# Perceiver layer: cross-attention, decayed self-attention, and a ternary-weight feed-forward block

A Trainium2 kernel in raw Bass, and a series of changes to it. Each change is traced through the code, then its result is given.

The kernel walks 14 context chunks of 896 rows by 16 heads, 224 units in all, keeping a running maximum, sum and accumulator per head. TensorE forms scores in `ps_s` and value products in `ps_u`, ScalarE takes exponentials, VectorE keeps the maxima and sums, and the sync queue loads context and transposes the probabilities into `pt`. Scaled queries, context and probabilities are split into fp16 high and low parts. A tail normalises each head, projects it, runs a decayed self-attention block and a feed-forward block with ternary weights, and stores one 128 by 512 result. Each engine has its own instruction stream, and counted semaphores order every buffer handed between them.

## The inputs

The reference program's inputs, by name, type and shape:

~~~text
x: float32 [1, 128, 512]
ctx_2048: float32 [1, 12544, 512]
L0_xattn_Wq: float32 [512, 2048]
L0_xattn_Wk: float32 [512, 2048]
L0_xattn_Wv: float32 [512, 2048]
L0_xattn_Wo: float32 [2048, 512]
L0_attn_log_decay: float32 [16]
L0_attn_Wq: float32 [512, 512]
L0_attn_Wk: float32 [512, 512]
L0_attn_Wv: float32 [512, 512]
L0_attn_Wo: float32 [512, 512]
L0_attn_Wg1: float32 [512, 32]
L0_attn_Wg2: float32 [32, 512]
L0_attn_norm_w: float32 [512]
L0_ffn_w1: float32 [2048, 512]
L0_ffn_b1: float32 [2048]
L0_ffn_ln_g: float32 [2048]
L0_ffn_ln_b: float32 [2048]
L0_ffn_w2: float32 [512, 2048]
L0_ffn_b2: float32 [512]
~~~

## The kernel

This version passes the check below.

~~~python
from contextlib import ExitStack
import concourse.bass as bass
from concourse import mybir
P = 128
D = 512
KC = D // P
H = 16
HD = 128
SKV = 12544
CT = 7
CW = CT * P
NCH = SKV // CW
NU = NCH * H
PIECES = H
CHW = KC * CW + CT * D
PW = CHW // PIECES
QW = 4 * PW
F = 2048
AH = 16
AHD = D // AH
WP = 16
LAG = 2
PREP = 12
ABS0 = PREP
W0 = ABS0 + 2 * WP + 13
FIN = NU - H
EPS = 1e-5
CTX_SCALE = 4.0
Q_SCALE = 16.0
P_SCALE = 2.0 ** 15
EXP_SCALE = float(HD) ** -0.5 / (CTX_SCALE * Q_SCALE)
BIG = 1e30
MAGIC = 1.5 * 2.0 ** 23
ALU = mybir.AluOpType
ACT = mybir.ActivationFunctionType
F32 = mybir.dt.float32
F16 = mybir.dt.float16
BF16 = mybir.dt.bfloat16
AX = mybir.AxisListType
ds = bass.ds
def perceiver_layer(nc, x_d, ctx_d, qk_d, vo_d, aw_d, wg1_d, wg2_d, w12_d, ld_d, normw_d, b1_d,
                    lng_d, lnb_d, b2_d, ident_d, diff_d, mask_d, out_d):
    es = ExitStack()
    with es:
        def sb(name, cols, dt=F32):
            return es.enter_context(nc.sbuf_tensor(name, [P, cols], dt))
        def pb(name, cols):
            return es.enter_context(nc.psum_tensor(name, [P, cols], F32))
        def sem(name):
            return es.enter_context(nc.semaphore(name))
        acc = sb("acc", H * D)
        qbuf = sb("qbuf", H * D)
        ctxbuf = sb("ctxbuf", 2 * CHW)
        raw = sb("raw", 2 * QW)
        prob = sb("prob", CW)
        pp = sb("pp", 2 * CW, F16)
        pt = sb("pt", 2 * 2 * CW, F16)
        tern = sb("tern", 2 * WP * D, BF16)
        wst = sb("wst", 2 * D)
        diff = sb("diff", P)
        mask = sb("mask", P)
        ident = sb("ident", P)
        identb = sb("identb", P, BF16)
        xin = sb("xin", D)
        x1 = sb("x1", D)
        x2 = sb("x2", D)
        wg1 = sb("wg1", KC * AHD)
        wg2 = sb("wg2", D)
        g1t = sb("g1t", P)
        ld = sb("ld", AH)
        nmax = sb("nmax", H + NU)
        lsum = sb("lsum", H + NU)
        rsum = sb("rsum", NU)
        alpha = sb("alpha", NU)
        mx = sb("mx", 4)
        rl = sb("rl", 1)
        wabs = sb("wabs", 2 * WP)
        wsc = sb("wsc", 8)
        st = sb("st", 64)
        ms = sb("ms", 4 * AH)
        q16 = qbuf[:, :].bitcast(F16)
        c16 = ctxbuf[:, :].bitcast(F16)
        QLO = H * D
        CPAR = 2 * CHW
        CLO = CHW
        NAT = KC * CW
        ring_qk = tern[:, :].bitcast(F32)
        SL = 2 * D
        ring_vo = ctxbuf
        aw_q = ctxbuf[:, 4 * SL:4 * SL + KC * D]
        aw_k, aw_v, aw_o = (ctxbuf[:, CHW + n * KC * D:CHW + (n + 1) * KC * D] for n in range(3))
        decay = raw[:, 0:AH * P]
        b1b = qbuf[:, 0:F]
        lngb = qbuf[:, F:2 * F]
        lnbb = qbuf[:, 2 * F:3 * F]
        b2b = qbuf[:, 3 * F:3 * F + D]
        nwb = qbuf[:, 3 * F + D:3 * F + 2 * D]
        xt = x2
        un = sb("un", D)
        ut = sb("ut", D)
        ot = sb("ot", P)
        qt = sb("qt", HD)
        mhalf = sb("mhalf", AH)
        def slot(k, n=1):
            return acc[:, k * D:(k + n) * D]
        def h_rows_t(n):
            return prob[:, n * D // 2:(n + 1) * D // 2].bitcast(BF16) if n < 3 else raw[:, 0:D // 2].bitcast(BF16)
        ps_s = pb("ps_s", 1024)
        ps_t = pb("ps_t", 1024)
        ps_u = pb("ps_u", 512)
        ps_a = pb("ps_a", 512)
        ps_b = pb("ps_b", 512)
        ps_c = pb("ps_c", 512)
        def h_turned(n):
            return (ps_t, ps_s)[n // 2][:, (n % 2) * D:(n % 2) * D + D // 2].bitcast(BF16)
        in_x = sem("in_x")
        in_const = sem("in_const")
        in_qk = [sem(f"in_qk{k}") for k in range(4)]
        in_vo = [sem(f"in_vo{k}") for k in range(4)]
        in_ctx0 = [sem(f"in_ctx0{k}") for k in range(4)]
        in_ctx = sem("in_ctx")
        sp_step = sem("sp_step")
        in_pt = sem("in_pt")
        in_w = [sem(f"in_w{k}") for k in range(2)]
        in_wq = [sem(f"in_wq{k}") for k in range(2)]
        in_aw = sem("in_aw")
        in_aw2 = [sem(f"in_aw2{n}") for n in range(3)]
        in_bc = sem("in_bc")
        zeroed = sem("zeroed")
        dve = sem("dve")
        lnx = sem("lnx")
        lna = sem("lna")
        ydone = sem("ydone")
        ytp = sem("ytp")
        ytc = sem("ytc")
        q_mm = sem("q_mm")
        q_cp = sem("q_cp")
        qk_mm = sem("qk_mm")
        q_hi = sem("q_hi")
        q_lo = sem("q_lo")
        dec_p = sem("dec_p")
        dec_e = sem("dec_e")
        dec_m = sem("dec_m")
        ctx_hi = sem("ctx_hi")
        ctx_lo = sem("ctx_lo")
        s_done = sem("s_done")
        mx_done = sem("mx_done")
        nm_done = sem("nm_done")
        exp_done = sem("exp_done")
        al_done = sem("al_done")
        hi_done = sem("hi_done")
        lo_done = sem("lo_done")
        u_done = sem("u_done")
        l_done = sem("l_done")
        acc_done = sem("acc_done")
        w_abs = sem("w_abs")
        w_sum = sem("w_sum")
        w_all = sem("w_all")
        w_step = sem("w_step")
        w_quant = sem("w_quant")
        rl_done = sem("rl_done")
        un_done = sem("un_done")
        ut_mm = sem("ut_mm")
        ut_cp = sem("ut_cp")
        o_mm = sem("o_mm")
        o_cp = sem("o_cp")
        out_mm = sem("out_mm")
        x1_done = sem("x1_done")
        x2_done = sem("x2_done")
        p_mm = sem("p_mm")
        a_exp = sem("a_exp")
        a_silu = sem("a_silu")
        g1_cp = sem("g1_cp")
        sc_mm = sem("sc_mm")
        sc_dec = sem("sc_dec")
        ao_mm = sem("ao_mm")
        ms_done = sem("ms_done")
        ms_r = sem("ms_r")
        an_done = sem("an_done")
        at_mm = sem("at_mm")
        at_cp = sem("at_cp")
        ap_mm = sem("ap_mm")
        f_sq = sem("f_sq")
        f_q = sem("f_q")
        f_tp = sem("f_tp")
        f_tc = sem("f_tc")
        h_mm = sem("h_mm")
        h_done = sem("h_done")
        h_exp = sem("h_exp")
        h_silu = sem("h_silu")
        h_gelu = sem("h_gelu")
        h_norm = sem("h_norm")
        h_sq = sem("h_sq")
        f2_q = sem("f2_q")
        f2_tp = sem("f2_tp")
        f2_tc = sem("f2_tc")
        f2_mm = sem("f2_mm")
        res = sem("res")
        stored = sem("stored")
        block = es.enter_context(nc.Block())
        @block.sync
        def _(sp):
            sp.dma_start(xin[:, :], x_d).then_inc(in_x, 16)
            sp.dma_start(ident[:, :], ident_d).then_inc(in_x, 16)
            for k in range(2):
                sp.dma_start(ring_qk[:, k * SL:(k + 1) * SL], qk_d[k]).then_inc(in_qk[k], 16)
            for k in range(2):
                sp.dma_start(raw[:, k * QW:(k + 1) * QW], ctx_d[k]).then_inc(in_ctx0[k], 16)
            for k in range(2, 4):
                sp.dma_start(ring_qk[:, k * SL:(k + 1) * SL], qk_d[k]).then_inc(in_qk[k], 16)
            for n in range(2, 4):
                sp.wait_ge(ctx_lo, 4 * (n - 1))
                sp.dma_start(raw[:, (n % 2) * QW:(n % 2 + 1) * QW], ctx_d[n]).then_inc(in_ctx0[n], 16)
            sp.dma_start(diff[:, :], diff_d).then_inc(in_const, 16)
            sp.dma_start(mask[:, :], mask_d).then_inc(in_const, 16)
            sp.dma_start(ld[:, :], ld_d.rearrange("(o n) -> o n", o=1).to_broadcast([P, AH])).then_inc(in_const, 16)
            sp.dma_start(wg1[:, :], wg1_d).then_inc(in_const, 16)
            sp.dma_start(wg2[0:AHD, :], wg2_d).then_inc(in_const, 16)
            for n in range(4, 6):
                sp.wait_ge(ctx_lo, 4 * (n - 1))
                if n > 4:
                    sp.wait_ge(in_ctx, 16)
                sp.dma_start(raw[:, (n % 2) * QW:(n % 2 + 1) * QW], ctx_d[n]).then_inc(in_ctx, 16)
            def prob_t(j, free=True):
                sp.wait_ge(lo_done, j + 1)
                sp.sem_inc(sp_step, 1)
                if free:
                    sp.wait_ge(u_done, j - 1)
                    sp.sem_inc(sp_step, 1)
                at = (j % 2) * 2 * CW
                sp.dma_start_transpose(pt[:, ds(at, 2 * CW)].rearrange("p (t q) -> p t q", q=P),
                                       pp[:, :]).then_inc(in_pt, 16)
            def load_ctx(i, k):
                sp.wait_ge(ctx_lo, i + PIECES + 1)
                sp.wait_ge(in_ctx, 4 * (i - 3) + 32)
                sp.dma_start(raw[:, k * QW:(k + 1) * QW], ctx_d[(i + 21) // 4]).then_inc(in_ctx, 16)
            prob_t(0, False)
            prob_t(1, False)
            for lo, hi in ((0, 7), (7, 11), (11, 25)):
                with sp.Fori(lo, hi) as g:
                    for k in range(8):
                        i = 8 * g + k
                        prob_t(i + LAG)
                        if k % 4 == 3:
                            load_ctx(i, k // 4)
                        if lo == 7:
                            n = i - (W0 - 1)
                            for q in range(2):
                                sp.wait_ge(in_w[q], 16 * (WP + 1))
                            sp.wait_ge(w_quant, n + (1 if k == 0 else 0))
                            sp.dma_start(wst[:, (k % 2) * D:(k % 2 + 1) * D], w12_d[n]).then_inc(in_wq[k % 2], 16)
            with sp.Fori(NU - 24, FIN) as i:
                prob_t(i + LAG)
            sp.wait_ge(u_done, FIN)
            for k in range(4):
                sp.dma_start(ring_vo[:, k * SL:(k + 1) * SL], vo_d[k]).then_inc(in_vo[k], 16)
            sp.dma_start(aw_q, aw_d[0]).then_inc(in_aw, 16)
            for i in range(FIN, FIN + LAG):
                prob_t(i + LAG)
            with sp.Fori(0, 3) as g:
                for k in range(4):
                    prob_t(4 * g + (FIN + 2 * LAG + k))
                    sp.wait_ge(out_mm, 4 * g + (k + 1))
                    sp.dma_start(ring_vo[:, k * SL:(k + 1) * SL], vo_d[4 * g + (k + 4)]).then_inc(in_vo[k], 16)
            sp.wait_ge(u_done, NU)
            for n, w in enumerate((aw_k, aw_v, aw_o)):
                sp.dma_start(w, aw_d[n + 1]).then_inc(in_aw2[n], 16)
            for dst, src, n in ((nwb, normw_d, D), (b1b, b1_d, F), (lngb, lng_d, F), (lnbb, lnb_d, F), (b2b, b2_d, D)):
                sp.dma_start(dst, src.rearrange("(o n) -> o n", o=1).to_broadcast([P, n])).then_inc(in_bc, 16)
            sp.wait_ge(res, 1)
            sp.dma_start(out_d, slot(15)).then_inc(stored, 16)
            sp.wait_ge(stored, 16)
        @block.gpsimd
        def _(pool):
            nc.gpsimd.memset(acc[:, :], 0.0).then_inc(acc_done, 1)
            nc.gpsimd.memset(nmax[:, 0:H], BIG).then_inc(zeroed, 1)
            nc.gpsimd.memset(mx[:, 1:2], 0.0).then_inc(q_lo, 1)
            nc.gpsimd.memset(lsum[:, 0:H], 0.0).then_inc(zeroed, 1)
            nc.gpsimd.memset(mhalf[:, :], -0.5).then_inc(zeroed, 1)
            pool.wait_ge(zeroed, 3)
            def rsqrt_guess(n, out, var, w):
                pool.wait_ge(lnx, n)
                nc.gpsimd.tensor_tensor(out, var, mhalf[:, 0:w], ALU.pow).then_inc(lna, 1)
            rsqrt_guess(1, st[:, 9:10], st[:, 8:9], 1)
            pool.wait_ge(w_sum, 1)
            nc.gpsimd.partition_all_reduce(wsc[:, 2:4], wsc[:, 0:2], P, bass.bass_isa.ReduceOp.add).then_inc(w_all, 1)
            rsqrt_guess(2, st[:, 9:10], st[:, 8:9], 1)
            rsqrt_guess(3, ms[:, 2 * AH:3 * AH], ms[:, AH:2 * AH], AH)
            for n in range(4, 8):
                k = 9 if n % 2 == 0 else 13
                rsqrt_guess(n, st[:, k:k + 1], st[:, k - 1:k], 1)
        @block.scalar
        def _(act):
            for k in range(2):
                act.dma_start(wst[:, k * D:(k + 1) * D], w12_d[k]).then_inc(in_w[k], 16)
            act.wait_ge(ytp, 1)
            nc.scalar.activation(xt[:, :], ps_t[:, 0:D], ACT.Copy).then_inc(ytc, 1)
            def q_copy(h):
                act.wait_ge(q_mm, h + 1)
                nc.scalar.activation(qt[:, :], ps_a[:, 0:HD], ACT.Copy).then_inc(q_cp, 1)
            def q_hi_part(h, k, load):
                act.wait_ge(qk_mm, h + 1)
                nc.scalar.activation(q16[:, ds(h * D, D)], ps_b[:, :], ACT.Copy, scale=Q_SCALE).then_inc(q_hi, 1)
                if load:
                    act.dma_start(ring_qk[:, k * SL:(k + 1) * SL], qk_d[h + 4]).then_inc(in_qk[k], 16)
            def exp_unit(u, first=False):
                act.wait_ge(nm_done, u + 1)
                if not first:
                    act.wait_ge(lo_done, u)
                nc.scalar.activation(prob[:, :], ps_s[:, 0:CW], ACT.Exp, bias=nmax[:, ds(u + H, 1)], scale=EXP_SCALE,
                                     accum_out=rsum[:, ds(u, 1)]).then_inc(exp_done, 1)
                nc.scalar.activation(alpha[:, ds(u, 1)], nmax[:, ds(u, 1)], ACT.Exp, bias=nmax[:, ds(u + H, 1)],
                                     scale=-1.0).then_inc(al_done, 1)
                act.wait_ge(exp_done, u + 1)
                if not first:
                    act.wait_ge(in_pt, 16 * u)
                nc.scalar.activation(pp[:, 0:CW], prob[:, :], ACT.Copy, scale=P_SCALE).then_inc(hi_done, 1)
            def split_hi(i):
                h = i % H
                act.wait_ge(in_ctx, 16 * (i // 4) + 16)
                nc.scalar.activation(c16[:, ds(((i // H + 1) % 2) * CPAR + h * PW, PW)],
                                     raw[:, ds((h % 8) * PW, PW)], ACT.Copy, scale=CTX_SCALE).then_inc(ctx_hi, 1)
            def main_unit(i):
                act.wait_ge(u_done, i)
                split_hi(i)
                exp_unit(i + LAG)
            for h in range(2):
                q_copy(h)
                q_hi_part(h, h, True)
            for n in range(4):
                act.wait_ge(in_ctx0[n], 16)
                nc.scalar.activation(c16[:, n * QW:(n + 1) * QW], raw[:, (n % 2) * QW:(n % 2 + 1) * QW], ACT.Copy,
                                     scale=CTX_SCALE).then_inc(ctx_hi, 4)
                if n == 1:
                    for h in range(2, 4):
                        q_copy(h)
                        q_hi_part(h, h, True)
            act.wait_ge(zeroed, 3)
            exp_unit(0, True)
            exp_unit(1)
            def prep_group(g, load):
                for k in range(4):
                    i = 4 * g + k
                    q_copy(i + 4)
                    exp_unit(i + LAG)
                    q_hi_part(i + 4, k, load)
                    split_hi(i)
            with act.Fori(0, 2) as g:
                prep_group(g, True)
            prep_group(2, False)
            with act.Fori(0, WP) as g:
                for k in range(2):
                    n = 2 * g + k
                    main_unit(n + ABS0)
                    act.wait_ge(in_w[k], 16 * g + 16)
                    nc.scalar.activation(un[:, :], wst[:, k * D:(k + 1) * D], ACT.Abs,
                                         accum_out=wabs[:, ds(n, 1)]).then_inc(w_abs, 1)
                    act.wait_ge(w_abs, n + 1)
                    act.dma_start(wst[:, k * D:(k + 1) * D], w12_d[(n + 2) % (2 * WP)]).then_inc(in_w[k], 16)
            with act.Fori(ABS0 + 2 * WP, FIN) as i:
                main_unit(i)
            for i in range(FIN, FIN + LAG):
                exp_unit(i + LAG)
            act.wait_ge(dec_p, 1)
            nc.scalar.activation(decay, decay, ACT.Exp).then_inc(dec_e, 1)
            def u_copy(h):
                act.wait_ge(ut_mm, h + 1)
                nc.scalar.activation(ut[:, :], ps_a[:, :], ACT.Copy).then_inc(ut_cp, 1)
            with act.Fori(0, H - 2 * LAG) as f:
                u_copy(f)
                exp_unit(f + (FIN + 2 * LAG))
            for f in range(H - 2 * LAG, H):
                u_copy(f)
            act.wait_ge(out_mm, H)
            nc.scalar.activation(x1[:, :], ps_c[:, :], ACT.Copy).then_inc(x1_done, 1)
            act.wait_ge(ytp, 2)
            nc.scalar.activation(slot(1), ps_t[:, 0:D], ACT.Copy).then_inc(ytc, 1)
            act.wait_ge(p_mm, 1)
            nc.scalar.activation(g1t[0:AHD, :], ps_a[0:AHD, 0:P], ACT.Copy).then_inc(g1_cp, 1)
            for n, src in enumerate((ps_s[:, 0:D], ps_s[:, D:2 * D])):
                act.wait_ge(p_mm, n + 2)
                nc.scalar.activation(slot(3 + 2 * n), src, ACT.Silu).then_inc(a_silu, 1)
            act.wait_ge(p_mm, 4)
            nc.scalar.activation(slot(12), ps_b[:, :], ACT.Tanh, scale=0.5).then_inc(a_exp, 1)
            act.wait_ge(p_mm, 5)
            nc.scalar.activation(slot(7), ps_a[:, :], ACT.Silu).then_inc(a_silu, 1)
            nc.scalar.activation(rl[0:1, :], mhalf[0:1, 0:1], ACT.Gelu)
            act.wait_ge(at_mm, 1)
            nc.scalar.activation(slot(1), ps_t[:, 0:D], ACT.Copy).then_inc(at_cp, 1)
            act.wait_ge(ap_mm, 1)
            nc.scalar.activation(x2[:, :], ps_c[:, :], ACT.Copy).then_inc(x2_done, 1)
            act.wait_ge(f_tp, 1)
            nc.scalar.activation(prob[:, :].bitcast(BF16)[:, 0:D], ps_a[:, 0:D // 2].bitcast(BF16), ACT.Copy).then_inc(f_tc, 1)
            def h_tanh(n):
                act.wait_ge(h_done, n + 1)
                nc.scalar.activation(slot(8 + n), slot(n), ACT.Tanh, scale=0.5).then_inc(h_exp, 1)
            h_tanh(0)
            h_tanh(1)
            for n in range(4):
                act.wait_ge(h_silu, n + 1)
                nc.scalar.activation(slot(4 + n), slot(8 + n), ACT.Gelu, scale=0.5).then_inc(h_gelu, 1)
                if n < 2:
                    h_tanh(n + 2)
            for n in range(4):
                act.wait_ge(h_norm, n + 1)
                nc.scalar.activation(slot(8 + n), slot(n), ACT.Square, accum_out=st[:, 20 + n:21 + n]).then_inc(h_sq, 1)
            for n in range(4):
                act.wait_ge(f2_tp, n + 1)
                nc.scalar.activation(h_rows_t(n), h_turned(n),
                                     ACT.Copy).then_inc(f2_tc, 1)
        @block.vector
        def _(v):
            chain = [0]
            def link(ins):
                chain[0] += 1
                ins.then_inc(dve, 1)
                v.wait_ge(dve, chain[0])
            guesses = [0]
            def refine(r, var, tmp):
                guesses[0] += 1
                v.wait_ge(lna, guesses[0])
                if var.shape[1] == 1:
                    link(nc.vector.scalar_tensor_tensor(tmp, r, var, r, ALU.mult, ALU.mult))
                else:
                    link(nc.vector.tensor_tensor(tmp, r, r, ALU.mult))
                    link(nc.vector.tensor_tensor(tmp, tmp, var, ALU.mult))
                link(nc.vector.tensor_scalar(tmp, tmp, -0.5, 1.5, ALU.mult, ALU.add))
                link(nc.vector.tensor_tensor(r, r, tmp, ALU.mult))
            def layer_norm(src, dst):
                link(nc.vector.bn_stats(st[:, 0:6], src))
                link(nc.vector.bn_aggr(st[:, 6:8], st[:, 0:6]))
                nc.vector.tensor_scalar(st[:, 8:9], st[:, 7:8], EPS, None, ALU.add).then_inc(lnx, 1)
                refine(st[:, 9:10], st[:, 8:9], st[:, 10:11])
                nc.vector.tensor_scalar(dst, src, st[:, 6:7], st[:, 9:10], ALU.subtract, ALU.mult).then_inc(ydone, 1)
            v.wait_ge(in_x, 32)
            link(nc.vector.tensor_copy(identb[:, :], ident[:, :]))
            layer_norm(xin[:, :], x1[:, :])
            def q_lo_part(h):
                v.wait_ge(q_hi, h + 1)
                nc.vector.scalar_tensor_tensor(q16[:, ds(h * D + QLO, D)], ps_b[:, :], Q_SCALE, q16[:, ds(h * D, D)],
                                               ALU.mult, ALU.subtract).then_inc(q_lo, 1)
            def max_unit(u):
                v.wait_ge(s_done, u + 1)
                nc.vector.reduce_max(mx[:, 0:1], ps_s[:, 0:CW], AX.X).then_inc(mx_done, 1)
                v.wait_ge(mx_done, u + 1)
                nc.vector.scalar_tensor_tensor(nmax[:, ds(u + H, 1)], mx[:, 0:1], -EXP_SCALE, nmax[:, ds(u, 1)],
                                               ALU.mult, ALU.min).then_inc(nm_done, 1)
            def lo_unit(u):
                v.wait_ge(hi_done, u + 1)
                nc.vector.scalar_tensor_tensor(pp[:, CW:2 * CW], prob[:, :], P_SCALE, pp[:, 0:CW], ALU.mult,
                                               ALU.subtract).then_inc(lo_done, 1)
            def split_lo(i):
                h = i % H
                par = ((i // H + 1) % 2) * CPAR
                v.wait_ge(ctx_hi, i + PIECES + 1)
                nc.vector.scalar_tensor_tensor(c16[:, ds(par + CLO + h * PW, PW)], raw[:, ds((h % 8) * PW, PW)],
                                               CTX_SCALE, c16[:, ds(par + h * PW, PW)], ALU.mult,
                                               ALU.subtract).then_inc(ctx_lo, 1)
            def acc_unit(i):
                h = i % H
                v.wait_ge(al_done, i + 1)
                nc.vector.scalar_tensor_tensor(lsum[:, ds(i + H, 1)], lsum[:, ds(i, 1)], alpha[:, ds(i, 1)],
                                               rsum[:, ds(i, 1)], ALU.mult, ALU.add).then_inc(l_done, 1)
                v.wait_ge(u_done, i + 1)
                nc.vector.scalar_tensor_tensor(acc[:, ds(h * D, D)], acc[:, ds(h * D, D)], alpha[:, ds(i, 1)],
                                               ps_u[:, :], ALU.mult, ALU.add).then_inc(acc_done, 1)
            def main_unit(i):
                split_lo(i)
                max_unit(i + LAG)
                lo_unit(i + LAG)
                acc_unit(i)
            for h in range(2):
                q_lo_part(h)
            for n in range(4):
                v.wait_ge(ctx_hi, 4 * (n + 1))
                nc.vector.scalar_tensor_tensor(c16[:, CLO + n * QW:CLO + (n + 1) * QW],
                                               raw[:, (n % 2) * QW:(n % 2 + 1) * QW], CTX_SCALE,
                                               c16[:, n * QW:(n + 1) * QW], ALU.mult, ALU.subtract).then_inc(ctx_lo, 4)
                if n == 1:
                    for h in range(2, 4):
                        q_lo_part(h)
            v.wait_ge(zeroed, 3)
            v.wait_ge(acc_done, 1)
            max_unit(0)
            lo_unit(0)
            max_unit(1)
            lo_unit(1)
            with v.Fori(0, PREP) as i:
                max_unit(i + LAG)
                lo_unit(i + LAG)
                q_lo_part(i + 4)
                split_lo(i)
                acc_unit(i)
            with v.Fori(PREP, W0 - 12) as i:
                main_unit(i)
            v.wait_ge(w_abs, 2 * WP)
            nc.vector.tensor_reduce(wsc[:, 0:2], wabs[:, :].rearrange("p (m n) -> p m n", m=2), AX.X,
                                    ALU.add).then_inc(w_sum, 1)
            nc.vector.memset(mx[:, 1:2], 0.0).then_inc(w_quant, 1)
            with v.Fori(W0 - 12, W0 - 8) as i:
                main_unit(i)
            v.wait_ge(w_all, 1)
            link(nc.vector.tensor_scalar(wsc[:, 6:8], wsc[:, 2:4], 1.0 / (F * D), 1e-5, ALU.mult, ALU.max))
            link(nc.vector.reciprocal(wsc[:, 4:6], wsc[:, 6:8]))
            with v.Fori(W0 - 8, W0) as i:
                main_unit(i)
            for m in range(2):
                with v.Fori(0, WP // 2) as g:
                    for k in range(2):
                        n = 2 * g + (m * WP + k)
                        main_unit(n + W0)
                        piece = wst[:, k * D:(k + 1) * D]
                        v.wait_ge(in_wq[k], 16 * g + 16 * (1 + m * WP // 2))
                        nc.vector.tensor_scalar(piece, piece, wsc[:, 4 + m:5 + m], MAGIC, ALU.mult,
                                                ALU.add).then_inc(w_step, 1)
                        v.wait_ge(w_step, 2 * n + 1)
                        nc.vector.tensor_scalar(piece, piece, -MAGIC, 1.0, ALU.add, ALU.min).then_inc(w_step, 1)
                        v.wait_ge(w_step, 2 * n + 2)
                        nc.vector.tensor_scalar(tern[:, ds(n * D, D)], piece, -1.0, None, ALU.max).then_inc(w_quant, 1)
            with v.Fori(W0 + 2 * WP, FIN) as i:
                main_unit(i)
            for i in range(FIN, FIN + LAG):
                max_unit(i + LAG)
                lo_unit(i + LAG)
                acc_unit(i)
            v.wait_ge(in_const, 16 * 5)
            dec3 = decay.rearrange("p (j e t) -> p j e t", j=4, e=4)
            ld3 = ld[:, :].rearrange("p (e j o) -> p j e o", e=4, o=1)
            for j in range(4):
                last = nc.vector.tensor_tensor(dec3[:, j], diff[:, :].rearrange("p (o t) -> p o t", o=1).to_broadcast([P, 4, P]),
                                               ld3[:, j].to_broadcast([P, 4, P]), ALU.mult)
            last.then_inc(dec_p, 1)
            def norm_head(f):
                v.wait_ge(l_done, f + (FIN + 1))
                nc.vector.reciprocal(rl[:, :], lsum[:, ds(f + NU, 1)]).then_inc(rl_done, 1)
                v.wait_ge(rl_done, f + 1)
                v.wait_ge(acc_done, f + (FIN + 2))
                nc.vector.tensor_scalar(un[:, :], acc[:, ds(f * D, D)], rl[:, 0:1], 1.0 / (P_SCALE * CTX_SCALE), ALU.mult,
                                        ALU.mult).then_inc(un_done, 1)
            def o_copy(f):
                v.wait_ge(o_mm, f + 1)
                nc.vector.tensor_copy(ot[:, :], ps_b[:, 0:P]).then_inc(o_cp, 1)
            with v.Fori(0, H - 2 * LAG) as f:
                norm_head(f)
                max_unit(f + (FIN + 2 * LAG))
                lo_unit(f + (FIN + 2 * LAG))
                o_copy(f)
                acc_unit(f + (FIN + LAG))
            v.wait_ge(dec_e, 1)
            for j in range(4):
                last = nc.vector.tensor_tensor(dec3[:, j], dec3[:, j], mask[:, :].rearrange("p (o t) -> p o t", o=1).to_broadcast([P, 4, P]),
                                               ALU.mult)
            last.then_inc(dec_m, 1)
            for f in range(H - 2 * LAG, H):
                norm_head(f)
                o_copy(f)
                if f < H - LAG:
                    acc_unit(f + FIN + LAG)
            v.wait_ge(x1_done, 1)
            layer_norm(x1[:, :], slot(0))
            v.wait_ge(dec_m, 1)
            for j in range(4):
                v.wait_ge(sc_mm, j + 1)
                src = (ps_s[:, 0:D], ps_s[:, D:2 * D], ps_t[:, 0:D], ps_t[:, D:2 * D])[j]
                nc.vector.tensor_tensor(slot(8 + j), src, decay[:, j * D:(j + 1) * D], ALU.mult).then_inc(sc_dec, 1)
            v.wait_ge(a_exp, 1)
            v.wait_ge(ao_mm, 1)
            link(nc.vector.scalar_tensor_tensor(slot(13), slot(12), 1.0, ps_u[:, :], ALU.add, ALU.mult))
            link(nc.vector.tensor_tensor(slot(14), slot(13), slot(13), ALU.mult))
            link(nc.vector.tensor_reduce(ms[:, 0:AH], slot(14).rearrange("p (h e) -> p h e", h=AH), AX.X, ALU.add))
            nc.vector.tensor_scalar(ms[:, AH:2 * AH], ms[:, 0:AH], 0.25 / AHD, EPS, ALU.mult, ALU.add).then_inc(lnx, 1)
            v.wait_ge(in_bc, 16 * 5)
            nc.vector.scalar_tensor_tensor(slot(13), slot(13), 0.5, nwb, ALU.mult, ALU.mult)
            refine(ms[:, 2 * AH:3 * AH], ms[:, AH:2 * AH], ms[:, 0:AH])
            nc.vector.tensor_tensor(slot(14).rearrange("p (h e) -> p h e", h=AH),
                                    slot(13).rearrange("p (h e) -> p h e", h=AH),
                                    ms[:, 2 * AH:3 * AH].rearrange("p (h o) -> p h o", o=1).to_broadcast([P, AH, AHD]),
                                    ALU.mult).then_inc(an_done, 1)
            v.wait_ge(x2_done, 1)
            def row_factors(w, both):
                refine(st[:, 13:14], st[:, 12:13], st[:, 10:11])
                if both:
                    link(nc.vector.tensor_tensor(st[:, 14:15], st[:, 9:10], st[:, 13:14], ALU.mult))
                f = st[:, 14:15] if both else st[:, 13:14]
                link(nc.vector.tensor_scalar(st[:, 17:18], st[:, 17:18], f, 1e-5, ALU.mult, ALU.max))
                link(nc.vector.reciprocal(st[:, 18:19], st[:, 17:18]))
                link(nc.vector.tensor_scalar(st[:, 18:19], st[:, 18:19], 127.0, f, ALU.mult, ALU.mult))
            def to_8_bits(y, dst, ready):
                link(nc.vector.tensor_scalar(y, y, st[:, 18:19], MAGIC, ALU.mult, ALU.add))
                link(nc.vector.tensor_scalar(y, y, MAGIC + 127.0, MAGIC - 128.0, ALU.min, ALU.max))
                nc.vector.tensor_scalar(dst, y, -MAGIC, None, ALU.add).then_inc(ready, 1)
            def back_factor(w):
                link(nc.vector.tensor_scalar(st[:, 19:20], st[:, 17:18], 1.0 / 127.0, wsc[:, 6 + w:7 + w], ALU.mult,
                                             ALU.mult))
            y = slot(0)
            link(nc.vector.bn_stats(st[:, 0:6], x2[:, :]))
            link(nc.vector.bn_aggr(st[:, 6:8], st[:, 0:6]))
            nc.vector.tensor_scalar(st[:, 8:9], st[:, 7:8], EPS, None, ALU.add).then_inc(lnx, 1)
            link(nc.vector.tensor_scalar(y, x2[:, :], st[:, 6:7], None, ALU.subtract))
            refine(st[:, 9:10], st[:, 8:9], st[:, 10:11])
            link(nc.vector.scalar_tensor_tensor(st[:, 12:13], st[:, 9:10], st[:, 7:8], st[:, 9:10], ALU.mult, ALU.mult))
            nc.vector.tensor_scalar(st[:, 12:13], st[:, 12:13], EPS, None, ALU.add).then_inc(lnx, 1)
            link(nc.vector.tensor_reduce(st[:, 17:18], y, AX.X, ALU.max, apply_absolute_value=True))
            row_factors(0, True)
            to_8_bits(y, slot(2)[:, 0:D // 2].bitcast(BF16), f_q)
            back_factor(0)
            def h_in(n):
                v.wait_ge(h_mm, n + 1)
                src = (ps_s[:, 0:D], ps_s[:, D:2 * D], ps_t[:, 0:D], ps_t[:, D:2 * D])[n]
                nc.vector.scalar_tensor_tensor(slot(n), src, st[:, 19:20], b1b[:, n * D:(n + 1) * D], ALU.mult,
                                               ALU.add).then_inc(h_done, 1)
            def h_silu_of(n):
                v.wait_ge(h_exp, n + 1)
                nc.vector.scalar_tensor_tensor(slot(8 + n), slot(8 + n), 1.0, slot(n), ALU.add,
                                               ALU.mult).then_inc(h_silu, 1)
            def h_stats(n):
                v.wait_ge(h_gelu, n + 1)
                link(nc.vector.bn_stats(st[:, 24 + 6 * n:30 + 6 * n], slot(4 + n)))
            h_in(0)
            h_in(1)
            h_silu_of(0)
            h_in(2)
            h_silu_of(1)
            h_stats(0)
            h_in(3)
            h_silu_of(2)
            h_stats(1)
            h_silu_of(3)
            h_stats(2)
            h_stats(3)
            link(nc.vector.bn_aggr(st[:, 6:8], st[:, 24:48]))
            nc.vector.tensor_scalar(st[:, 8:9], st[:, 7:8], EPS, None, ALU.add).then_inc(lnx, 1)
            for n in range(4):
                last = nc.vector.scalar_tensor_tensor(slot(n), slot(4 + n), st[:, 6:7], lngb[:, n * D:(n + 1) * D],
                                                      ALU.subtract, ALU.mult)
            link(last)
            refine(st[:, 9:10], st[:, 8:9], st[:, 10:11])
            for n in range(4):
                nc.vector.scalar_tensor_tensor(slot(n), slot(n), st[:, 9:10], lnbb[:, n * D:(n + 1) * D], ALU.mult,
                                               ALU.add).then_inc(h_norm, 1)
            v.wait_ge(h_norm, 2)
            nc.vector.tensor_reduce(st[:, 48:49], slot(0, 2), AX.X, ALU.max, apply_absolute_value=True)
            v.wait_ge(h_sq, 4)
            link(nc.vector.tensor_reduce(st[:, 16:17], st[:, 20:24], AX.X, ALU.add))
            nc.vector.tensor_scalar(st[:, 12:13], st[:, 16:17], 1.0 / F, EPS, ALU.mult, ALU.add).then_inc(lnx, 1)
            v.wait_ge(h_norm, 4)
            link(nc.vector.tensor_reduce(st[:, 49:50], slot(2, 2), AX.X, ALU.max, apply_absolute_value=True))
            link(nc.vector.tensor_tensor(st[:, 17:18], st[:, 48:49], st[:, 49:50], ALU.max))
            row_factors(1, False)
            for n in range(4):
                to_8_bits(slot(n), slot(12 + n // 2)[:, (n % 2) * D // 2:(n % 2 + 1) * D // 2].bitcast(BF16), f2_q)
            back_factor(1)
            link(nc.vector.tensor_tensor(slot(14), x2[:, :], b2b, ALU.add))
            v.wait_ge(f2_mm, 1)
            nc.vector.scalar_tensor_tensor(slot(15), ps_c[:, :], st[:, 19:20], slot(14), ALU.mult,
                                           ALU.add).then_inc(res, 1)
        @block.tensor
        def _(pe):
            mm = nc.tensor.matmul
            def transposes(dst, src, n, idn):
                for k in range(n):
                    last = nc.tensor.transpose(dst[:, k * P:(k + 1) * P], src[:, k * P:(k + 1) * P], idn[:, :])
                return last
            pe.wait_ge(ydone, 1)
            transposes(ps_t, x1, KC, ident).then_inc(ytp, 1)
            pe.wait_ge(ytc, 1)
            def q_head(h, k):
                w = ring_qk[:, k * SL:(k + 1) * SL]
                pe.wait_ge(in_qk[k], 4 * (h - k) + 16)
                for c in range(KC):
                    last = mm(ps_a[:, 0:HD], w[:, c * HD:(c + 1) * HD], xt[:, c * P:(c + 1) * P], start=(c == 0),
                              stop=(c == KC - 1))
                last.then_inc(q_mm, 1)
            def q_prime(h, k):
                w = ring_qk[:, k * SL:(k + 1) * SL]
                pe.wait_ge(q_cp, h + 1)
                pe.wait_ge(q_lo, h + 1)
                for c in range(KC):
                    last = mm(ps_b[:, c * P:(c + 1) * P], w[:, D + c * P:D + (c + 1) * P], qt[:, :], start=True,
                              stop=True)
                last.then_inc(qk_mm, 1)
            def scores(u, first=False):
                if not first:
                    pe.wait_ge(exp_done, u)
                q = (u % H) * D
                par = ((u // H) % 2) * CPAR
                for c in range(KC):
                    for part, parts in ((0, (0, CLO)), (QLO, (0,))):
                        for o in parts:
                            for a, n in ((0, 512), (512, CW - 512)):
                                last = mm(ps_s[:, a:a + n], q16[:, ds(q + (part + c * P), P)],
                                          c16[:, ds(par + (o + c * CW + a), n)],
                                          start=(c == 0 and part == 0 and o == 0), stop=(c == KC - 1 and part == QLO))
                last.then_inc(s_done, 1)
            def values(i, tiles=range(CT)):
                if 0 in tiles:
                    pe.wait_ge(in_pt, 16 * i + 16)
                    pe.wait_ge(acc_done, i + 1)
                par = ((i // H) % 2) * CPAR
                turned = (i % 2) * 2 * CW
                for t in tiles:
                    for p, o in ((0, 0), (0, CLO), (CW, 0)):
                        last = mm(ps_u[:, :], pt[:, ds(turned + (p + t * P), P)],
                                  c16[:, ds(par + (o + NAT + t * D), D)],
                                  start=(t == 0 and p == 0 and o == 0), stop=(t == CT - 1 and p == CW),
                                  skip_group_check=True)
                if CT - 1 in tiles:
                    last.then_inc(u_done, 1)
            for h in range(2):
                q_head(h, h)
                q_prime(h, h)
            pe.wait_ge(ctx_lo, 8)
            pe.wait_ge(q_lo, 2 + 1)
            for h in range(2, 4):
                q_head(h, h)
                q_prime(h, h)
            scores(0, True)
            pe.wait_ge(q_lo, 4 + 1)
            scores(1)
            pe.wait_ge(ctx_lo, PIECES)
            with pe.Fori(0, PREP // 4) as g:
                for k in range(4):
                    i = 4 * g + k
                    q_head(i + 4, k)
                    scores(i + LAG)
                    q_prime(i + 4, k)
                    values(i)
            pe.wait_ge(q_lo, H + 1)
            with pe.Fori(PREP, FIN) as i:
                pe.wait_ge(ctx_lo, i + PIECES)
                scores(i + LAG)
                values(i)
            pe.wait_ge(ctx_lo, NCH * PIECES)
            for i in range(FIN, FIN + LAG):
                scores(i + LAG)
                values(i)
            mm(ps_c[:, :], ident[:, :], xin[:, :], start=True, stop=False, skip_group_check=True)
            def finish(f, k, unit=None, last_scores=None):
                w = ring_vo[:, k * SL:(k + 1) * SL]
                pe.wait_ge(un_done, f + 1)
                transposes(ps_a, un, KC, ident).then_inc(ut_mm, 1)
                if unit is not None:
                    values(unit, range(4))
                pe.wait_ge(in_vo[k], 4 * (f - k) + 16)
                pe.wait_ge(ut_cp, f + 1)
                for c in range(KC):
                    last = mm(ps_b[:, 0:HD], w[:, c * HD:(c + 1) * HD], ut[:, c * P:(c + 1) * P], start=(c == 0),
                              stop=(c == KC - 1))
                last.then_inc(o_mm, 1)
                if unit is not None:
                    values(unit, range(4, CT))
                pe.wait_ge(o_cp, f + 1)
                mm(ps_c[:, :], ot[:, :], w[:, D:2 * D], start=False, stop=False, skip_group_check=True).then_inc(out_mm, 1)
            with pe.Fori(0, 3) as g:
                for k in range(4):
                    f = 4 * g + k
                    scores(f + (FIN + 2 * LAG))
                    finish(f, k, f + (FIN + LAG))
            for k in range(4):
                f = H - 4 + k
                finish(f, k, f + FIN + LAG if f < H - LAG else None)
            def keep_warm(n):
                for _ in range(n):
                    mm(ps_s[:, 0:D], identb[:, :], tern[:, 0:D], start=True, stop=True)
            keep_warm(14)
            pe.wait_ge(ydone, 2)
            transposes(ps_t, acc, KC, ident).then_inc(ytp, 1)
            pe.wait_ge(ytc, 2)
            yt = slot(1)
            for c in range(KC):
                last = mm(ps_a[0:AHD, 0:P], wg1[:, c * AHD:(c + 1) * AHD], yt[:, c * P:(c + 1) * P], start=(c == 0),
                          stop=(c == KC - 1))
            last.then_inc(p_mm, 1)
            for n, (w, s) in enumerate(((aw_q, in_aw), (aw_k, in_aw2[0]))):
                pe.wait_ge(s, 16)
                for e in range(KC):
                    for c in range(KC):
                        last = mm(ps_s[:, n * D + e * P:n * D + (e + 1) * P], w[:, c * D + e * P:c * D + (e + 1) * P],
                                  yt[:, c * P:(c + 1) * P], start=(c == 0), stop=(c == KC - 1))
                last.then_inc(p_mm, 1)
            pe.wait_ge(g1_cp, 1)
            mm(ps_b[:, :], g1t[0:AHD, :], wg2[0:AHD, :], start=True, stop=True).then_inc(p_mm, 1)
            pe.wait_ge(in_aw2[1], 16)
            for c in range(KC):
                last = mm(ps_a[:, :], yt[:, c * P:(c + 1) * P], aw_v[:, c * D:(c + 1) * D], start=(c == 0),
                          stop=(c == KC - 1))
            last.then_inc(p_mm, 1)
            pe.wait_ge(a_silu, 2)
            for j in range(4):
                dst = (ps_s, ps_s, ps_t, ps_t)[j]
                for e in range(4):
                    last = mm(dst[:, (j % 2) * D + e * P:(j % 2) * D + (e + 1) * P],
                              slot(5)[AHD * j:AHD * (j + 1), e * P:(e + 1) * P],
                              slot(3)[AHD * j:AHD * (j + 1), e * P:(e + 1) * P], start=True, stop=True)
                last.then_inc(sc_mm, 1)
            pe.wait_ge(a_silu, 3)
            for j in range(4):
                pe.wait_ge(sc_dec, j + 1)
                for e in range(4):
                    h = 4 * e + j
                    last = mm(ps_u[:, h * AHD:(h + 1) * AHD], slot(8 + j)[:, e * P:(e + 1) * P],
                              slot(7)[:, h * AHD:(h + 1) * AHD], start=True, stop=True)
            last.then_inc(ao_mm, 1)
            mm(ps_c[:, :], ident[:, :], x1[:, :], start=True, stop=False)
            keep_warm(16)
            pe.wait_ge(an_done, 1)
            transposes(ps_t, slot(14), KC, ident).then_inc(at_mm, 1)
            pe.wait_ge(at_cp, 1)
            pe.wait_ge(in_aw2[2], 16)
            for c in range(KC):
                last = mm(ps_c[:, :], slot(1)[:, c * P:(c + 1) * P], aw_o[:, c * D:(c + 1) * D], start=False,
                          stop=(c == KC - 1))
            last.then_inc(ap_mm, 1)
            def second(n):
                pe.wait_ge(f2_tc, n + 1)
                for k in range(4):
                    c = 4 * n + k
                    last = mm(ps_c[:, :], h_rows_t(n)[:, k * P:(k + 1) * P], tern[:, WP * D + c * D:WP * D + (c + 1) * D],
                              start=(c == 0), stop=(c == WP - 1), skip_group_check=True)
                return last
            keep_warm(28)
            pe.wait_ge(f_q, 1)
            transposes(ps_a[:, 0:D // 2].bitcast(BF16), slot(2)[:, 0:D // 2].bitcast(BF16), KC, identb).then_inc(f_tp, 1)
            pe.wait_ge(f_tc, 1)
            pe.wait_ge(w_quant, 2 * WP + 1)
            rows_t = prob[:, :].bitcast(BF16)
            for n in range(4):
                for c in range(KC):
                    dst = (ps_s, ps_s, ps_t, ps_t)[n]
                    last = mm(dst[:, (n % 2) * D:(n % 2 + 1) * D], rows_t[:, c * P:(c + 1) * P],
                              tern[:, c * F + n * D:c * F + (n + 1) * D], start=(c == 0), stop=(c == KC - 1))
                last.then_inc(h_mm, 1)
            pe.wait_ge(h_norm, 1)
            keep_warm(24)
            for n in range(4):
                pe.wait_ge(f2_q, n + 1)
                src = slot(12 + n // 2)[:, (n % 2) * D // 2:(n % 2 + 1) * D // 2].bitcast(BF16)
                transposes(h_turned(n), src, 4, identb).then_inc(f2_tp, 1)
                if n:
                    second(n - 1)
            last = second(3)
            last.then_inc(f2_mm, 1)
def kernel(x, ctx_2048, L0_xattn_Wq, L0_xattn_Wk, L0_xattn_Wv, L0_xattn_Wo, L0_attn_log_decay, L0_attn_Wq,
           L0_attn_Wk, L0_attn_Wv, L0_attn_Wo, L0_attn_Wg1, L0_attn_Wg2, L0_attn_norm_w, L0_ffn_w1, L0_ffn_b1,
           L0_ffn_ln_g, L0_ffn_ln_b, L0_ffn_w2, L0_ffn_b2):
    import numpy as np
    import concourse.bacc as bacc
    from concourse.bass_utils import run_bass_kernel_spmd
    def rows(w):
        n, m = w.shape[0] // P, w.shape[1]
        return w.reshape(n, P, m).transpose(1, 0, 2).reshape(P, n * m)
    ctx = np.asarray(ctx_2048).reshape(NCH, CT, P, D)
    ctx_t = ctx.reshape(NCH, CW, KC, P).transpose(0, 3, 2, 1).reshape(NCH, P, KC * CW)
    ctx_n = ctx.transpose(0, 2, 1, 3).reshape(NCH, P, CT * D)
    packed = np.concatenate([ctx_t, ctx_n], axis=2).reshape(NCH, P, 4, QW).transpose(0, 2, 1, 3)
    def heads(w):
        return np.asarray(w).reshape(KC, P, H, HD).transpose(2, 1, 0, 3).reshape(H, P, KC * HD)
    wk_t = np.asarray(L0_xattn_Wk).T.reshape(H, HD, D)
    wo = np.asarray(L0_xattn_Wo).reshape(H, HD, D)
    s, t = np.arange(P)[:, None], np.arange(P)[None, :]
    w1 = rows(np.asarray(L0_ffn_w1).T).reshape(P, WP, D).transpose(1, 0, 2)
    w2 = np.asarray(L0_ffn_w2).T.reshape(WP, P, D)
    arrays = {
        "x": np.asarray(x).reshape(P, D),
        "ctx": packed.reshape(NCH * 4, P, QW),
        "qk": np.concatenate([heads(L0_xattn_Wq), wk_t], axis=2),
        "vo": np.concatenate([heads(L0_xattn_Wv), wo], axis=2),
        "aw": np.stack([rows(np.asarray(w)) for w in (L0_attn_Wq, L0_attn_Wk, L0_attn_Wv, L0_attn_Wo)]),
        "wg1": rows(np.asarray(L0_attn_Wg1)),
        "wg2": np.asarray(L0_attn_Wg2),
        "w12": np.concatenate([w1, w2], axis=0),
        "ld": np.asarray(L0_attn_log_decay),
        "normw": np.asarray(L0_attn_norm_w),
        "b1": np.asarray(L0_ffn_b1),
        "lng": np.asarray(L0_ffn_ln_g),
        "lnb": np.asarray(L0_ffn_ln_b),
        "b2": np.asarray(L0_ffn_b2),
        "ident": np.eye(P, dtype=np.float32),
        "diff": np.maximum(t - s, 0).astype(np.float32),
        "mask": (t >= s).astype(np.float32),
    }
    nc = bacc.Bacc("TRN2", target_bir_lowering=False, num_devices=1)
    ins, args = {}, []
    for name, a in arrays.items():
        a = np.ascontiguousarray(a)
        ins[f"in_{name}"] = a
        args.append(nc.dram_tensor(f"in_{name}", a.shape, mybir.dt.from_np(a.dtype), kind="ExternalInput").ap())
    out = nc.dram_tensor("out", [P, D], F32, kind="ExternalOutput").ap()
    perceiver_layer(nc, *args, out)
    r = run_bass_kernel_spmd(nc, [ins], core_ids=[0])
    return r.results[0]["out"].reshape(1, P, D)
~~~

## The check

Each version is built for the chip and then run in the instruction-level simulator with its race detector on. The run must end, and the outputs must be finite and agree with the reference within bounds. A version can fail by a data race (a PSUM bank conflict among them), a semaphore race, a deadlock, NaN or inf, wrong values, a read of memory that it has not written, or a refusal by the build. The simulator fills memory that was never written with NaN and refuses most reads of bytes that still belong to an earlier tile.

## Change 1, to the kernel above

This one passes the check and is taken as given; a later change starts from it.

~~~diff
--- before.py
+++ after.py
@@ -103,6 +103,8 @@
         mhalf = sb("mhalf", AH)
         def slot(k, n=1):
             return acc[:, k * D:(k + n) * D]
+        def raw0(n):
+            return raw[:, n * QW:(n + 1) * QW] if n < 2 else acc[:, H // 2 * D + (n - 2) * QW:H // 2 * D + (n - 1) * QW]
         def h_rows_t(n):
             return prob[:, n * D // 2:(n + 1) * D // 2].bitcast(BF16) if n < 3 else raw[:, 0:D // 2].bitcast(BF16)
         ps_s = pb("ps_s", 1024)
~~~

## Change 2, on top of change 1

~~~diff
--- before.py
+++ after.py
@@ -204,22 +204,21 @@
         def _(sp):
             sp.dma_start(xin[:, :], x_d).then_inc(in_x, 16)
             sp.dma_start(ident[:, :], ident_d).then_inc(in_x, 16)
+            sp.dma_start(ring_qk[:, 0:SL], qk_d[0]).then_inc(in_qk[0], 16)
             for k in range(2):
-                sp.dma_start(ring_qk[:, k * SL:(k + 1) * SL], qk_d[k]).then_inc(in_qk[k], 16)
-            for k in range(2):
-                sp.dma_start(raw[:, k * QW:(k + 1) * QW], ctx_d[k]).then_inc(in_ctx0[k], 16)
+                sp.dma_start(raw0(k), ctx_d[k]).then_inc(in_ctx0[k], 16)
+            sp.dma_start(ring_qk[:, SL:2 * SL], qk_d[1]).then_inc(in_qk[1], 16)
+            for k in range(2, 4):
+                sp.dma_start(raw0(k), ctx_d[k]).then_inc(in_ctx0[k], 16)
             for k in range(2, 4):
                 sp.dma_start(ring_qk[:, k * SL:(k + 1) * SL], qk_d[k]).then_inc(in_qk[k], 16)
-            for n in range(2, 4):
-                sp.wait_ge(ctx_lo, 4 * (n - 1))
-                sp.dma_start(raw[:, (n % 2) * QW:(n % 2 + 1) * QW], ctx_d[n]).then_inc(in_ctx0[n], 16)
             sp.dma_start(diff[:, :], diff_d).then_inc(in_const, 16)
             sp.dma_start(mask[:, :], mask_d).then_inc(in_const, 16)
             sp.dma_start(ld[:, :], ld_d.rearrange("(o n) -> o n", o=1).to_broadcast([P, AH])).then_inc(in_const, 16)
             sp.dma_start(wg1[:, :], wg1_d).then_inc(in_const, 16)
             sp.dma_start(wg2[0:AHD, :], wg2_d).then_inc(in_const, 16)
             for n in range(4, 6):
-                sp.wait_ge(ctx_lo, 4 * (n - 1))
+                sp.wait_ge(ctx_lo, 4 * (n - 3))
                 if n > 4:
                     sp.wait_ge(in_ctx, 16)
                 sp.dma_start(raw[:, (n % 2) * QW:(n % 2 + 1) * QW], ctx_d[n]).then_inc(in_ctx, 16)
@@ -274,7 +273,6 @@
             sp.wait_ge(stored, 16)
         @block.gpsimd
         def _(pool):
-            nc.gpsimd.memset(acc[:, :], 0.0).then_inc(acc_done, 1)
             nc.gpsimd.memset(nmax[:, 0:H], BIG).then_inc(zeroed, 1)
             nc.gpsimd.memset(mx[:, 1:2], 0.0).then_inc(q_lo, 1)
             nc.gpsimd.memset(lsum[:, 0:H], 0.0).then_inc(zeroed, 1)
@@ -471,22 +469,26 @@
                 max_unit(i + LAG)
                 lo_unit(i + LAG)
                 acc_unit(i)
-            for h in range(2):
-                q_lo_part(h)
-            for n in range(4):
+            def ctx0_lo(n):
                 v.wait_ge(ctx_hi, 4 * (n + 1))
-                nc.vector.scalar_tensor_tensor(c16[:, CLO + n * QW:CLO + (n + 1) * QW],
-                                               raw[:, (n % 2) * QW:(n % 2 + 1) * QW], CTX_SCALE,
+                nc.vector.scalar_tensor_tensor(c16[:, CLO + n * QW:CLO + (n + 1) * QW], raw0(n), CTX_SCALE,
                                                c16[:, n * QW:(n + 1) * QW], ALU.mult, ALU.subtract).then_inc(ctx_lo, 4)
-                if n == 1:
-                    for h in range(2, 4):
-                        q_lo_part(h)
+            v.wait_ge(q_mm, 1)
+            nc.vector.tensor_copy(qt[:, :], ps_a[:, 0:HD]).then_inc(q_cp, 1)
+            ctx0_lo(0)
+            q_lo_part(0)
+            ctx0_lo(1)
+            ctx0_lo(2)
             v.wait_ge(zeroed, 3)
-            v.wait_ge(acc_done, 1)
             max_unit(0)
+            q_lo_part(1)
+            ctx0_lo(3)
             lo_unit(0)
+            q_lo_part(2)
             max_unit(1)
             lo_unit(1)
+            q_lo_part(3)
+            v.wait_ge(acc_done, 1)
             with v.Fori(0, PREP) as i:
                 max_unit(i + LAG)
                 lo_unit(i + LAG)
@@ -681,19 +683,20 @@
                     last = mm(ps_b[:, c * P:(c + 1) * P], w[:, D + c * P:D + (c + 1) * P], qt[:, :], start=True,
                               stop=True)
                 last.then_inc(qk_mm, 1)
-            def scores(u, first=False):
+            def scores(u, first=False, blocks=range(KC)):
                 if not first:
                     pe.wait_ge(exp_done, u)
                 q = (u % H) * D
                 par = ((u // H) % 2) * CPAR
-                for c in range(KC):
+                for c in blocks:
                     for part, parts in ((0, (0, CLO)), (QLO, (0,))):
                         for o in parts:
                             for a, n in ((0, 512), (512, CW - 512)):
                                 last = mm(ps_s[:, a:a + n], q16[:, ds(q + (part + c * P), P)],
                                           c16[:, ds(par + (o + c * CW + a), n)],
                                           start=(c == 0 and part == 0 and o == 0), stop=(c == KC - 1 and part == QLO))
-                last.then_inc(s_done, 1)
+                if KC - 1 in blocks:
+                    last.then_inc(s_done, 1)
             def values(i, tiles=range(CT)):
                 if 0 in tiles:
                     pe.wait_ge(in_pt, 16 * i + 16)
@@ -708,17 +711,20 @@
                                   skip_group_check=True)
                 if CT - 1 in tiles:
                     last.then_inc(u_done, 1)
-            for h in range(2):
-                q_head(h, h)
-                q_prime(h, h)
+            q_head(0, 0)
+            q_prime(0, 0)
+            pe.wait_ge(q_lo, 1 + 1)
+            pe.wait_ge(ctx_lo, 4)
+            scores(0, True, range(0, 2))
+            q_head(1, 1)
             pe.wait_ge(ctx_lo, 8)
-            pe.wait_ge(q_lo, 2 + 1)
-            for h in range(2, 4):
-                q_head(h, h)
-                q_prime(h, h)
-            scores(0, True)
-            pe.wait_ge(q_lo, 4 + 1)
+            scores(0, True, range(2, 4))
+            q_prime(1, 1)
+            q_head(2, 2)
+            q_prime(2, 2)
             scores(1)
+            q_head(3, 3)
+            q_prime(3, 3)
             pe.wait_ge(ctx_lo, PIECES)
             with pe.Fori(0, PREP // 4) as g:
                 for k in range(4):
~~~

The change loads the first four context pieces through `raw0`, reorders startup on the sync, vector and tensor queues, and drops Pool's `acc` memset. Two things are to be checked: whether `acc` is zero and `acc_done` reaches 1 before the first `values` and `acc_unit`, and whether the scalar queue's startup agrees with the new `raw0` slices, `qt` copy and `q_cp` counts.

`acc_done` was raised by the deleted Pool memset and is raised by `acc_unit`. Vector's `v.wait_ge(acc_done, 1)` stands before the first `acc_unit`, and `values(0)` waits for 1 as well, so the count stays at 0. `raw0(2)` and `raw0(3)` also leave context in `acc[:, 4096:7680]`. This fault lies behind all of Vector's startup work.

Scalar's startup is unedited. `q_head(0, 0)` writes `ps_a` and raises `q_mm` to 1. Vector's new `v.wait_ge(q_mm, 1)` and the `act.wait_ge(q_mm, h + 1)` of `q_copy(0)` both wake on that increment. Each then reads `ps_a[:, 0:HD]`, writes `qt` and increments `q_cp`, with no semaphore between them. The Trainium skill's PSUM page counts two engines' simultaneous reads of one bank and quadrant as a collision that can return wrong data.

A circle waits behind it: `q_head(1, 1)` follows `pe.wait_ge(ctx_lo, 4)`, `ctx0_lo(0)` needs `ctx_hi` 4, and Scalar raises `ctx_hi` only after `q_copy(1)`. The first head's unordered reads of `ps_a` come before it.

Verdict: it fails with a data race.

Result: the version failed with a data race.

~~~text
PsumBankConflict: PSUM bank conflict (core 0): Activation READ(ps_a) and the earlier DVE READ(ps_a) both use PSUM bank 5, partitions 0-31, and nothing orders them: the earlier instruction is DVE instruction #9 and engine Activation is only synchronized with DVE instructions through #8. Two engines may not access one 2048-byte PSUM bank within the same 32-partition quadrant at the same time, reads included and whether or not their bytes overlap (here partitions 0-127 on DVE and 0-127 on Activation): the bank is one single-ported RAM per partition and the hardware does not arbitrate. On trn2 the NEFF runs to completion and NRT reports TRAINIUM_NC_ERROR_TYPE_PSUM_COLLISION (NRT_EXEC_COMPLETED_WITH_ERR, code 1004), a colliding read can return corrupted data and a colliding Activation or DVE write is mostly dropped; measured for every pairing of a PE write, an Activation read or write and a DVE read or write in one block, clean across quadrants and across banks. Order the two with a semaphore wait, or put them on different banks. (neuron-cc's scheduler fences such pairs, in a pass concourse does not run; Tile serializes the accesses to each PSUM bank.)
[cut]
~~~

## Change 3, to the kernel above

This one passes the check and is taken as given; a later change starts from it.

~~~diff
--- before.py
+++ after.py
@@ -802,7 +802,6 @@
                               slot(7)[:, h * AHD:(h + 1) * AHD], start=True, stop=True)
             last.then_inc(ao_mm, 1)
             mm(ps_c[:, :], ident[:, :], x1[:, :], start=True, stop=False)
-            keep_warm(16)
             pe.wait_ge(an_done, 1)
             transposes(ps_t, slot(14), KC, ident).then_inc(at_mm, 1)
             pe.wait_ge(at_cp, 1)
~~~

## Change 4, to the kernel above

~~~diff
--- before.py
+++ after.py
@@ -111,8 +111,6 @@
         ps_a = pb("ps_a", 512)
         ps_b = pb("ps_b", 512)
         ps_c = pb("ps_c", 512)
-        def h_turned(n):
-            return (ps_t, ps_s)[n // 2][:, (n % 2) * D:(n % 2) * D + D // 2].bitcast(BF16)
         in_x = sem("in_x")
         in_const = sem("in_const")
         in_qk = [sem(f"in_qk{k}") for k in range(4)]
@@ -406,7 +404,7 @@
                 nc.scalar.activation(slot(8 + n), slot(n), ACT.Square, accum_out=st[:, 20 + n:21 + n]).then_inc(h_sq, 1)
             for n in range(4):
                 act.wait_ge(f2_tp, n + 1)
-                nc.scalar.activation(h_rows_t(n), h_turned(n),
+                nc.scalar.activation(h_rows_t(n), ps_t[:, n * D // 2:(n + 1) * D // 2].bitcast(BF16),
                                      ACT.Copy).then_inc(f2_tc, 1)
         @block.vector
         def _(v):
@@ -835,7 +833,7 @@
             for n in range(4):
                 pe.wait_ge(f2_q, n + 1)
                 src = slot(12 + n // 2)[:, (n % 2) * D // 2:(n % 2 + 1) * D // 2].bitcast(BF16)
-                transposes(h_turned(n), src, 4, identb).then_inc(f2_tp, 1)
+                transposes(ps_t[:, n * D // 2:(n + 1) * D // 2].bitcast(BF16), src, 4, identb).then_inc(f2_tp, 1)
                 if n:
                     second(n - 1)
             last = second(3)
~~~

The change removes `h_turned` and places the four groups of transposed second-layer rows side by side in `ps_t`, `D // 2` columns each. Two things are to be checked: whether the tensor engine's transposes of one group and the scalar engine's copy of another never access one `ps_t` bank together, and whether `h_in` has finished reading `ps_t` before the transposes overwrite it.

`ps_t` has 1024 fp32 columns, two banks of 512. With `D // 2` = 256 columns a group, groups 0 and 1 fill columns 0 to 511, one bank, and groups 2 and 3 fill the other. The transposes of group 0 raise `f2_tp` to 1, which starts Scalar's copy of that group. The tensor queue then passes `pe.wait_ge(f2_q, n + 1)` at `n` = 1, a Vector count, and transposes into columns 256 to 511. Its next wait on Scalar, `f2_tc` 1, is inside `second(0)`, after those transposes. Scalar's read and the tensor engine's write therefore share a bank unordered. Groups 2 and 3 repeat this later in the second bank.

`h_in(3)` raises `h_done` to 4, then `h_exp` 4, `h_silu` 4 and `h_gelu` 4 follow in turn, and `h_stats(3)` waits for the last. `h_norm` is raised after it, and `pe.wait_ge(h_norm, 1)` precedes the transposes of all four groups, so `h_in` has finished.

The Trainium skill's PSUM page makes a write against a read in one bank and quadrant a hardware collision even on disjoint columns.

Verdict: it fails with a data race.

Result: the version failed with a data race.

~~~text
PsumBankConflict: PSUM bank conflict (core 0): PE WRITE(ps_t) and the earlier Activation READ(ps_t) both use PSUM bank 2, partitions 0-31, and nothing orders them: the earlier instruction is Activation instruction #1036 and engine PE is only synchronized with Activation instructions through #1035. Two engines may not access one 2048-byte PSUM bank within the same 32-partition quadrant at the same time, reads included and whether or not their bytes overlap (here partitions 0-127 on Activation and 0-127 on PE): the bank is one single-ported RAM per partition and the hardware does not arbitrate. On trn2 the NEFF runs to completion and NRT reports TRAINIUM_NC_ERROR_TYPE_PSUM_COLLISION (NRT_EXEC_COMPLETED_WITH_ERR, code 1004), a colliding read can return corrupted data and a colliding Activation or DVE write is mostly dropped; measured for every pairing of a PE write, an Activation read or write and a DVE read or write in one block, clean across quadrants and across banks. Order the two with a semaphore wait, or put them on different banks. (neuron-cc's scheduler fences such pairs, in a pass concourse does not run; Tile serializes the accesses to each PSUM bank.)
[cut]
~~~

## Change 5, on top of change 3

~~~diff
--- before.py
+++ after.py
@@ -119,7 +119,6 @@
         in_vo = [sem(f"in_vo{k}") for k in range(4)]
         in_ctx0 = [sem(f"in_ctx0{k}") for k in range(4)]
         in_ctx = sem("in_ctx")
-        sp_step = sem("sp_step")
         in_pt = sem("in_pt")
         in_w = [sem(f"in_w{k}") for k in range(2)]
         in_wq = [sem(f"in_wq{k}") for k in range(2)]
@@ -221,12 +220,12 @@
                 if n > 4:
                     sp.wait_ge(in_ctx, 16)
                 sp.dma_start(raw[:, (n % 2) * QW:(n % 2 + 1) * QW], ctx_d[n]).then_inc(in_ctx, 16)
-            def prob_t(j, free=True):
+            def prob_t(j, first=False, free=True):
                 sp.wait_ge(lo_done, j + 1)
-                sp.sem_inc(sp_step, 1)
+                if not first:
+                    sp.wait_ge(in_pt, 16 * j)
                 if free:
                     sp.wait_ge(u_done, j - 1)
-                    sp.sem_inc(sp_step, 1)
                 at = (j % 2) * 2 * CW
                 sp.dma_start_transpose(pt[:, ds(at, 2 * CW)].rearrange("p (t q) -> p t q", q=P),
                                        pp[:, :]).then_inc(in_pt, 16)
@@ -234,8 +233,8 @@
                 sp.wait_ge(ctx_lo, i + PIECES + 1)
                 sp.wait_ge(in_ctx, 4 * (i - 3) + 32)
                 sp.dma_start(raw[:, k * QW:(k + 1) * QW], ctx_d[(i + 21) // 4]).then_inc(in_ctx, 16)
-            prob_t(0, False)
-            prob_t(1, False)
+            prob_t(0, True, False)
+            prob_t(1, False, False)
             for lo, hi in ((0, 7), (7, 11), (11, 25)):
                 with sp.Fori(lo, hi) as g:
                     for k in range(8):
@@ -275,7 +274,6 @@
             nc.gpsimd.memset(acc[:, :], 0.0).then_inc(acc_done, 1)
             nc.gpsimd.memset(nmax[:, 0:H], BIG).then_inc(zeroed, 1)
             nc.gpsimd.memset(mx[:, 1:2], 0.0).then_inc(q_lo, 1)
-            nc.gpsimd.memset(lsum[:, 0:H], 0.0).then_inc(zeroed, 1)
             nc.gpsimd.memset(mhalf[:, :], -0.5).then_inc(zeroed, 1)
             pool.wait_ge(zeroed, 3)
             def rsqrt_guess(n, out, var, w):
@@ -287,8 +285,7 @@
             rsqrt_guess(2, st[:, 9:10], st[:, 8:9], 1)
             rsqrt_guess(3, ms[:, 2 * AH:3 * AH], ms[:, AH:2 * AH], AH)
             for n in range(4, 8):
-                k = 9 if n % 2 == 0 else 13
-                rsqrt_guess(n, st[:, k:k + 1], st[:, k - 1:k], 1)
+                rsqrt_guess(n, st[:, 9:10], st[:, 8:9], 1)
         @block.scalar
         def _(act):
             for k in range(2):
@@ -335,7 +332,7 @@
                     for h in range(2, 4):
                         q_copy(h)
                         q_hi_part(h, h, True)
-            act.wait_ge(zeroed, 3)
+            act.wait_ge(zeroed, 2)
             exp_unit(0, True)
             exp_unit(1)
             def prep_group(g, load):
@@ -759,10 +756,6 @@
             for k in range(4):
                 f = H - 4 + k
                 finish(f, k, f + FIN + LAG if f < H - LAG else None)
-            def keep_warm(n):
-                for _ in range(n):
-                    mm(ps_s[:, 0:D], identb[:, :], tern[:, 0:D], start=True, stop=True)
-            keep_warm(14)
             pe.wait_ge(ydone, 2)
             transposes(ps_t, acc, KC, ident).then_inc(ytp, 1)
             pe.wait_ge(ytc, 2)
@@ -810,14 +803,6 @@
                 last = mm(ps_c[:, :], slot(1)[:, c * P:(c + 1) * P], aw_o[:, c * D:(c + 1) * D], start=False,
                           stop=(c == KC - 1))
             last.then_inc(ap_mm, 1)
-            def second(n):
-                pe.wait_ge(f2_tc, n + 1)
-                for k in range(4):
-                    c = 4 * n + k
-                    last = mm(ps_c[:, :], h_rows_t(n)[:, k * P:(k + 1) * P], tern[:, WP * D + c * D:WP * D + (c + 1) * D],
-                              start=(c == 0), stop=(c == WP - 1), skip_group_check=True)
-                return last
-            keep_warm(28)
             pe.wait_ge(f_q, 1)
             transposes(ps_a[:, 0:D // 2].bitcast(BF16), slot(2)[:, 0:D // 2].bitcast(BF16), KC, identb).then_inc(f_tp, 1)
             pe.wait_ge(f_tc, 1)
@@ -829,15 +814,17 @@
                     last = mm(dst[:, (n % 2) * D:(n % 2 + 1) * D], rows_t[:, c * P:(c + 1) * P],
                               tern[:, c * F + n * D:c * F + (n + 1) * D], start=(c == 0), stop=(c == KC - 1))
                 last.then_inc(h_mm, 1)
-            pe.wait_ge(h_norm, 1)
-            keep_warm(24)
-            for n in range(4):
+            for n in range(2):
                 pe.wait_ge(f2_q, n + 1)
-                src = slot(12 + n // 2)[:, (n % 2) * D // 2:(n % 2 + 1) * D // 2].bitcast(BF16)
-                transposes(h_turned(n), src, 4, identb).then_inc(f2_tp, 1)
-                if n:
-                    second(n - 1)
-            last = second(3)
+                transposes(ps_t[:, n * D:(n + 1) * D].bitcast(BF16), slot(8 + n).bitcast(BF16), 8,
+                           identb).then_inc(f2_tp, 1)
+            for n in range(2):
+                pe.wait_ge(f2_tc, n + 1)
+                ht = prob[:, :].bitcast(BF16) if n == 0 else raw[:, 0:D].bitcast(BF16)
+                for k in range(8):
+                    c = 8 * n + k
+                    last = mm(ps_c[:, :], ht[:, k * P:(k + 1) * P], tern[:, WP * D + c * D:WP * D + (c + 1) * D],
+                              start=(c == 0), stop=(c == WP - 1))
             last.then_inc(f2_mm, 1)
 def kernel(x, ctx_2048, L0_xattn_Wq, L0_xattn_Wk, L0_xattn_Wv, L0_xattn_Wo, L0_attn_log_decay, L0_attn_Wq,
            L0_attn_Wk, L0_attn_Wv, L0_attn_Wo, L0_attn_Wg1, L0_attn_Wg2, L0_attn_norm_w, L0_ffn_w1, L0_ffn_b1,
~~~

The change replaces `sp_step` with waits on `in_pt`, drops the `lsum` memset and remaining `keep_warm` calls, redirects the last `rsqrt_guess` calls, and regroups the tensor queue's second-layer transposes in two halves. Two things are to be checked: whether `zeroed` reaches the count each waiter expects with `lsum` initialised, and whether `f2_q`, `f2_tp`, `f2_tc` and their buffers match across engines.

Two Pool memsets still increment `zeroed`, those of `nmax` and `mhalf`; the third, of `lsum[:, 0:H]`, is deleted. Scalar's wait was lowered to 2, but `pool.wait_ge(zeroed, 3)` and Vector's `v.wait_ge(zeroed, 3)` still ask for 3. Pool stops at count 2, in front of `rsqrt_guess(1, st[:, 9:10], st[:, 8:9], 1)`.

Vector's first `layer_norm` raises `lnx` to 1, and `refine` waits for `lna` 1, which that Pool call would give. `ydone` stays 0, so the tensor queue holds at `pe.wait_ge(ydone, 1)`. `ytp` stays 0, so Scalar holds at `act.wait_ge(ytp, 1)`. `ctx_hi` and `ctx_lo` stay 0, so the sync queue holds at `ctx_lo` 4. All five queues are stopped.

Further faults lie behind that point. The tensor queue raises `f2_tp` to 2 while Scalar's loop waits up to 4, and it transposes `slot(8)` and `slot(9)` while Vector puts the 8-bit rows in `slot(12)` and `slot(13)`. The first sixteen `acc_unit` calls read the unset `lsum` columns, and column 13 of `st` loses its guess.

Verdict: it deadlocks.

Result: the version deadlocked.

~~~text
DeadlockException: Deadlock detected!
simulate(): machine quiescent with 22 timeline(s) still parked — deadlock:
  core 0 I-1377: parked on SemWait { wait: SyncWait { sync_type: semaphore, id: 128, ant_name: Some("lna"), wait_mode: sem_ge_imm, wait_value: Some(1), wait_reg: None }, receive_overhead_ns: 7 }
  core 0 I-1379: parked on DeviceAcquire { device: Engine { engine: DVE, component: WAIT_STAGE }, role: OTHER, parts: DeviceParts { mask: 65535, mode: 0 } }
  core 0 I-1381: parked on DeviceAcquire { device: Engine { engine: DVE, component: WAIT_STAGE }, role: OTHER, parts: DeviceParts { mask: 65535, mode: 0 } }
  core 0 I-1383: parked on DeviceAcquire { device: Engine { engine: DVE, component: WAIT_STAGE }, role: OTHER, parts: DeviceParts { mask: 65535, mode: 0 } }
[cut]
~~~
